# A change to a kernel

A Trainium2 kernel in raw Bass. Each change is traced through the code before it is run; then its result is given, and at the end why.

## The inputs

From the reference program:

~~~python
kernel_name = 'mk_gnn_preln_d4_gnn_r64_5a35c5'
~~~

The reference program's inputs, by name, type and shape:

~~~text
x: float32 [10000, 512]
src: int32 [5000]
dst: int32 [5000]
edge_attr_128: float32 [5000, 128]
edge_type_8: int32 [5000]
edge_weight: float32 [5000]
L0_gnn_W1: float32 [640, 1280]
L0_gnn_b1: float32 [1280]
L0_gnn_W2: float32 [1280, 1280]
L0_gnn_b2: float32 [1280]
L0_gnn_W3: float32 [1792, 640]
L0_gnn_b3: float32 [640]
L0_gnn_W4: float32 [640, 512]
L0_gnn_b4: float32 [512]
L1_gnn_W: float32 [512, 512]
L1_gnn_a_src: float32 [8, 64]
L1_gnn_a_dst: float32 [8, 64]
L1_gnn_et_emb: float32 [8, 8]
L1_gnn_ln_gamma: float32 [512]
L1_gnn_ln_beta: float32 [512]
L2_gnn_W: float32 [512, 512]
L2_gnn_b: float32 [512]
L3_gnn_W_gcn: float32 [512, 128]
L3_gnn_b_gcn: float32 [128]
L3_gnn_W_fc: float32 [512, 128]
L3_gnn_b_fc: float32 [512]
~~~

## The kernel

This version passes the check below. Parts that the changes do not touch are left out, as marked.

~~~python
import concourse.bass as bass
from concourse import mybir
from contextlib import ExitStack
F32 = mybir.dt.float32
F32R = mybir.dt.float32r
I32 = mybir.dt.int32
U32 = mybir.dt.uint32
U16 = mybir.dt.uint16
ALU = mybir.AluOpType
ACT = mybir.ActivationFunctionType
P = 128
NODES = 10000
EDGES = 5000
F = 512
# ... lines 15 to 24 left out
GROUP = 4
# ... lines 26 to 29 left out
NT = 80
# ... lines 31 to 33 left out
ROWS_N = NT * P
ROWS_T = ROWS_E + ET
EPS = 1e-5
XV = F + 2
# ... lines 38 to 55 left out
def layer_norm_std(act, st, eps):
    return act.activation(st["std"][:, :], st["mv"][:, :, 1], ACT.Sqrt, bias=eps[:, 0:1])
def layer_norm_scale(dve, st, steps, base, norm_ready, times=None):
    dve.reciprocal(st["rstd"][:, :], st["std"][:, :]).then_inc(steps, 1)
    dve.wait_ge(steps, base)
    if times is not None:
        dve.tensor_tensor(st["rstd"][:, :], st["rstd"][:, :], times, ALU.mult).then_inc(steps, 1)
        dve.wait_ge(steps, base + 1)
    dve.scalar_tensor_tensor(out=st["shift"][:, :], in0=st["mv"][:, :, 0], scalar=-1.0, in1=st["rstd"][:, :],
                             op0=ALU.mult, op1=ALU.mult).then_inc(norm_ready, 1)
def relu_norm(act, out, x, st, i):
    return act.activation(out, x, ACT.Relu, bias=st["shift"][:, i:i + 1], scale=st["rstd"][:, i:i + 1])
class Core:
# ... lines 69 to 77 left out
    def sem(self, name):
        self.sems.append(self.nc.alloc_semaphore(name))
        return self.sems[-1]
# ... lines 81 to 84 left out
    def stats(self, stack, name):
        return {"go": self.sem(name + "_lngo"), "raw": self.sb(stack, name + "_raw", [P, 2 * GROUP, 6]),
                "mv": self.sb(stack, name + "_mv", [P, 2 * GROUP, 2]),
                "std": self.sb(stack, name + "_std", [P, 2 * GROUP]),
                "rstd": self.sb(stack, name + "_rstd", [P, 2 * GROUP]),
# ... lines 90 to 96 left out
def three(pe, out, a, b, first, last):
    (ah, al), (bh, bl) = a, b
    pe.matmul(out, ah, bh, start=first, stop=False)
    pe.matmul(out, ah, bl, start=False, stop=False)
    return pe.matmul(out, al, bh, start=False, stop=last)
def prepare(nc, core, a, keep, l0):
    sem = core.sem
# ... lines 104 to 112 left out
    x_loaded, ln_step, var_ready, std_ready, norm_ready, x_normed = (sem("a_" + n) for n in ("x", "lnstep", "var", "std", "norm", "xnormed"))
# ... lines 114 to 116 left out
    with ExitStack() as st:
# ... lines 118 to 140 left out
        root = sb("root", [P, NT])
# ... lines 142 to 163 left out
        with nc.Block() as block:
# ... lines 165 to 181 left out
            def _(act):
# ... lines 183 to 201 left out
                act.copy(b2h[:, :, :], over(b2c[:, :].unsqueeze(2), [P, KH, P])).then_inc(b2_hi, 1)
# ... lines 203 to 223 left out
                act.wait_ge(norm_ready, 1)
# ... lines 225 to 228 left out
                act.activation(root[:, :], found[:, :], ACT.Sqrt).then_inc(root_ready, 1)
# ... lines 230 to 251 left out
            def _(dve):
# ... lines 253 to 284 left out
                dve.tensor_tensor(b2l[:, :, :], over(b2c[:, :].unsqueeze(2), [P, KH, P]), b2h[:, :, :].bitcast(F32),
# ... lines 286 to 297 left out
                def body(it, b, more, stat=False):
# ... lines 299 to 305 left out
                    for q, (part, width) in enumerate(((0, P), (1, NT), (2, P), (3, NT))):
                        cols = over(hl[:, part, bass.ds(g * GROUP, GROUP)].unsqueeze(2), [P, GROUP, width])
                        dve.tensor_tensor(onehot[:, q, :, 0:width], over(iota_f[:, 0:width].unsqueeze(1), [P, GROUP, width]),
                                          cols, ALU.is_equal).then_inc(onehot_ready, 1)
                    dve.wait_ge(onehot_ready, g * 6 + 4)
                    for k, v in enumerate((val, val2)):
                        dve.tensor_tensor(rowed[:, :, k * NT:(k + 1) * NT], onehot[:, 3, :, 0:NT],
                                          over(v[:, bass.ds(g * GROUP, GROUP)].unsqueeze(2), [P, GROUP, NT]),
# ... lines 314 to 320 left out
                def factors(types):
                    if 0 in types:
                        step(dve.memset(fac, 1.0))
                    for k in types:
                        step(dve.tensor_scalar(pick[:, :], typ_i[:, :], float(k), None, ALU.is_equal))
                        step(dve.tensor_tensor(term[:, :, :], over(pick[:, :].unsqueeze(2), [P, ET, HEADS]),
                                               over(emb[:, k * HEADS:(k + 1) * HEADS].unsqueeze(1), [P, ET, HEADS]), ALU.mult))
                        step(dve.tensor_tensor(fac, fac, term[:, :, :], ALU.add))
                    if HEADS - 1 in types:
                        step(dve.tensor_tensor(fac, fac, over(wgt[:, :].unsqueeze(2), [P, ET, HEADS]), ALU.mult))
# ... lines 331 to 339 left out
                layer_norm_scale(dve, stt, ln_step, 2 * GROUP + 1, norm_ready)
# ... lines 341 to 349 left out
                step(dve.reciprocal(keep["dis"][:, 0:NT], root[:, :]))
# ... lines 351 to 412 left out
def layer0_edges(nc, core, a, keep, l0, T0):
    sem = core.sem
# ... lines 415 to 418 left out
    ln_step, var_ready, std_ready, norm_ready, h_ready = (sem("b_" + n) for n in ("lnstep", "var", "std", "norm", "h"))
# ... lines 420 to 427 left out
    with ExitStack() as st:
        sb = lambda n, s, d=F32: core.sb(st, "b_" + n, s, d)
        X = l0["X"]
# ... lines 431 to 434 left out
        R = sb("R", [P, GROUP * P])
# ... lines 436 to 448 left out
        with nc.Block() as block:
# ... lines 450 to 479 left out
            def _(act):
                def root(r):
                    act.wait_ge(var_ready, r * 8 + 8)
                    layer_norm_std(act, stt, keep["eps"]).then_inc(std_ready, 1)
                    act.wait_ge(norm_ready, r + 1)
                def norm_rows(first):
                    for i in (first, first + 1):
                        xi = X[:, i // GROUP, i % GROUP, :]
                        relu_norm(act, xi, xi, stt, i).then_inc(h_ready, 1)
# ... lines 489 to 523 left out
                with act.Fori(0, ER) as r:
# ... lines 525 to 528 left out
                    for m in range(KH):
# ... lines 530 to 532 left out
                        if m == 5:
                            root(r)
                        if m >= 6:
                            norm_rows(2 * (m - 6))
# ... lines 537 to 540 left out
            def _(dve):
                dve.memset(ones[:, :], 1.0).then_inc(dve_init, 1)
                dve.wait_ge(dve_init, 1)
                dve.tensor_copy(Yh[:, :, IN:IN + 2], over(ones[:, :].unsqueeze(1), [P, 2, 2])).then_inc(dve_init, 1)
                dve.tensor_scalar(Yl[:, :, IN:IN + 2], over(ones[:, :].unsqueeze(1), [P, 2, 2]), 0.0, None, ALU.mult).then_inc(dve_init, 1)
                dve.memset(carry[:, :], 0.0).then_inc(dve_init, 1)
                def norm(r):
# ... lines 548 to 551 left out
                    layer_norm_scale(dve, stt, ln_step, r * 9 + 9, norm_ready)
# ... lines 553 to 560 left out
                def build_match(r, b):
                    dve.wait_ge(sum_ready, r * 8 + 4 * b)
                    g = r * 8 + 4 * b
                    dve.tensor_tensor(match[:, :, :], rows16[:, bass.ds(g * P, GROUP * P)].rearrange("p (j q) -> p j q", q=P),
                                      over(keep["dst"][:, bass.ds(g, GROUP)].unsqueeze(2), [P, GROUP, P]),
                                      ALU.is_equal).then_inc(match_ready, 1)
                def sums(r, t):
                    dve.wait_ge(carry_ready, r * 16 + (2 * t + 2))
                    dve.reciprocal(inv[:, :], s[:, 1, HALF:HALF + 1]).then_inc(cnt_inv, 1)
# ... lines 570 to 608 left out
            def _(pe):
# ... lines 610 to 619 left out
                            mm = pe.transpose(tp[:, k % 2, j * P:(j + 1) * P], rows, keep["ident"][:, :])
                        mm.then_inc(tp_ready, 1)
                def first(r, b, m):
                    k = 10 * b + m
                    pe.wait_ge(hid_hi, r * 20 + max(k - 1, 0))
                    for c in range(KI):
                        if m == 0:
                            pe.wait_ge(tp_free, r * 10 + (5 * b + c + 1 + 2))
                        mm = three(pe, hid[:, m % 2, :],
                                   (l0["W1h"][:, c, m * P:(m + 1) * P], l0["W1l"][:, c, m * P:(m + 1) * P]),
                                   (hTh[:, c, :], hTl[:, c, :]), c == 0, c == KI - 1)
                    mm.then_inc(hid_ready, 1)
                def second(r, b, j):
                    t = 4 * b + j
                    nr, nb, during = turn_plan(r, t)
                    for h in range(2):
                        pe.wait_ge(y_out[h], r * 8 + t)
                        for k in range(KH):
                            if j == 0 and h == 0:
                                pe.wait_ge(hid_lo, r * 20 + (10 * b + k + 1))
                            w = slice(h * HALF, (h + 1) * HALF)
                            mm = three(pe, y[:, h, 0:HALF], (Rh[:, k, j * P:(j + 1) * P], Rl[:, k, j * P:(j + 1) * P]),
                                       (l0["W23h"][:, k, w], l0["W23l"][:, k, w]), k == 0, k == KH - 1)
                        mm.then_inc(y_ready[h], 1)
                        transpose(nr, nb, during[h:h + 1])
                    if j:
                        sum_runs(r, t - 1)
                def turn(r, more):
                    for m in range(2, KH):
                        first(r, 0, m)
                    for j in range(GROUP):
                        second(r, 0, j)
                    for m in range(KH):
                        first(r, 1, m)
                        if m == 1:
                            sum_runs(r, 3)
                    for j in range(GROUP):
                        second(r, 1, j)
                    if more:
                        for m in range(2):
                            first(r + 1, 0, m)
                    sum_runs(r, 7)
                def sum_runs(r, t):
                    pe.wait_ge(row_ready, r * 8 + (t + 1))
                    pe.wait_ge(match_ready, r * 2 + (t // 4 + 1))
                    pe.wait_ge(sum_scaled, r * 16 + 2 * t)
                    pe.wait_ge(carry_ready, r * 16 + 2 * t)
                    for h in range(2):
                        w = slice(h * HALF, h * HALF + SW[h])
                        pe.matmul(s[:, h, 0:SW[h]], match[:, t % 4, :], Yh[:, t % 2, w], start=True, stop=False)
                        mm = pe.matmul(s[:, h, 0:SW[h]], match[:, t % 4, :], Yl[:, t % 2, w], start=False, stop=True)
                    mm.then_inc(sum_ready, 1)
                pe.sem_inc(tp_free, 2)
                pe.sem_inc(h_ready, 2 * GROUP)
                transpose(0, 0, range(KI))
                for m in range(2):
                    first(0, 0, m)
                with nc.Fori(0, ER - 1, engines=[pe.engine], hint_back_edge=True) as r:
                    turn(r, True)
                turn(ER - 1, False)
Z_SLOT = ((0, 1), (2, 3), (4,), ())
def layer0_nodes(nc, core, a, keep, T0, x1):
    sem = core.sem
    w3_loaded, w_loaded, w_hi, w_lo, init = sem("c_w3"), sem("c_w"), sem("c_whi"), sem("c_wlo"), sem("c_init")
    x_loaded = [sem("c_x0"), sem("c_x1")]
    res_loaded = [sem("c_r0"), sem("c_r1")]
    run_loaded = [sem("c_g0"), sem("c_g1")]
    idx_staged, go, res_ready = sem("c_idx"), sem("c_go"), sem("c_res")
    ln_step, var_ready, std_ready, norm_ready, h_ready = (sem("c_" + n) for n in ("lnstep", "var", "std", "norm", "h"))
# ... lines 689 to 695 stand in the diff
    with ExitStack() as st:
        sb = lambda n, s, d=F32: core.sb(st, "c_" + n, s, d)
        X = sb("X", [P, 2, GROUP, F])
        XB = sb("XB", [P, 2, GROUP, XV])
        G = sb("G", [P, 2, GROUP, IN])
        idx = sb("idx", [P, GT], I32)
        stt = core.stats(st, "c")
        one = core.stats(st, "c1")
        hTh, hTl = sb("hTh", [P, 2, KF, GROUP * P], F32R), sb("hTl", [P, 2, KF, GROUP * P], F32R)
        U = sb("U", [P, 2, GROUP, IN])
        R = sb("R", [P, 2, GROUP * P])
        zh, zl = sb("zh", [P, 2, KI, GROUP * P], F32R), sb("zl", [P, 2, KI, GROUP * P], F32R)
        W3h, W3l = sb("W3h", [P, KF, IN], F32R), sb("W3l", [P, KF, IN], F32R)
        W4h, W4l = sb("W4h", [P, KI, F], F32R), sb("W4l", [P, KI, F], F32R)
        b3, b4 = sb("b3", [P, KI]), sb("b4", [P, F])
        tp = core.ps(st, "c_tp_ps", [P, 2, 512])
        u = core.ps(st, "c_u_ps", [P, 4, 512])
        o = core.ps(st, "c_o_ps", [P, 2, 512])
        W3raw = U[:, 0, :, :]
        W4raw = U[:, 1, :, :].rearrange("p j n -> p (j n)").rearrange("p (k n) -> p k n", k=KI)
        with nc.Block() as block:
            @block.sync
            def _(sp):
                def load(g, b):
                    sp.dma_start(X[:, b, :, :], group_rows(a["x"], g, F)).then_inc(x_loaded[b], 16)
                def load_last(buf, b, sems):
                    for p, n in LAST:
                        at = (NG - 1) * GROUP * P + p * GROUP
                        sp.dma_start(buf[p:p + n, b, :, 0:F], a["x"][at:at + n * GROUP, :].rearrange("(p j) f -> p j f", p=n)
                                     ).then_inc(sems[b], 16)
                def residual(g, b):
                    sp.dma_start(XB[:, b, :, 0:F], group_rows(a["x"], g, F)).then_inc(res_loaded[b], 16)
                def store(r, g, b):
                    sp.wait_ge(x1_ready, r * 2 + (b + 1))
                    sp.dma_start(group_rows(x1, g, XV), XB[:, b, :, :]).then_inc(stored[b], 16)
                for b in range(2):
                    load(b, b)
                sp.dma_start(W3raw, a["L0_gnn_W3"][0:F, :].rearrange("(k p) n -> p k n", p=P)).then_inc(w3_loaded, 16)
                sp.dma_start(W4raw, a["L0_gnn_W4"].rearrange("(k p) n -> p k n", p=P)).then_inc(w_loaded, 16)
                sp.dma_start(b3[:, :], a["L0_gnn_b3"].rearrange("(k p) -> p k", p=P),
                             allow_slow_non_contiguous=True).then_inc(w_loaded, 16)
                sp.dma_start(b4[:, :], a["L0_gnn_b4"].rearrange("(o n) -> o n", o=1).broadcast_to([P, F])).then_inc(w_loaded, 16)
                sp.wait_ge(init, 2)
                with sp.Fori(0, NR - 2) as r:
                    sp.wait_ge(tp_ready, r * TPR + 2 * KF)
                    for b in range(2):
                        load(r * 2 + (2 + b), b)
                    for b in range(2):
                        sp.wait_ge(stored[b], r * 16)
                        residual(r * 2 + b, b)
                    for b in range(2):
                        store(r, r * 2 + b, b)
                for r in (NR - 2, NR - 1):
                    sp.wait_ge(tp_ready, r * TPR + 2 * KF)
                    for b in range(2):
                        if r == NR - 1:
                            load(b, b)
                        elif b:
                            load_last(X, b, x_loaded)
                        else:
                            load(2 * r + 2, b)
                    for b in range(2):
                        sp.wait_ge(stored[b], 16 * r)
                        if r == NR - 1 and b:
                            load_last(XB, b, res_loaded)
                        else:
                            residual(2 * r + b, b)
                    for b in range(2):
                        store(r, 2 * r + b, b)
                for b in range(2):
                    sp.wait_ge(stored[b], 16 * NR)
                    sp.wait_ge(x_loaded[b], 16 * (NR + 1) + 16 * b)
            @block.gpsimd
            def _(pool):
                pool.memset(G[:, :, :, :], 0.0).then_inc(init, 1)
                pool.memset(XB[:, 1, :, :], 0.0).then_inc(init, 1)
                pool.wait_ge(w_loaded, 48)
                pool.wait_ge(init, 2)
                def round_(r, late):
                    pool.tensor_copy(idx[:, :], keep["slot"][:, bass.ds(r * GT, GT)]).then_inc(idx_staged, 1)
                    pool.wait_ge(idx_staged, r + 1)
                    pool.wait_ge(u_out, r * (2 * GT) + 4)
                    pool.sem_inc(go, 1)
                    for i in range(GT):
                        pool.indirect_dma_start(G[:, i // GROUP, i % GROUP, :], None, T0[:, :],
                                                bass.IndirectOffsetOnAxis(idx[:, i:i + 1], 0),
                                                bounds_check=ROWS_E - 1, oob_is_err=False).then_inc(run_loaded[i // GROUP], 16)
                    for b in range(2):
                        pool.wait_ge(res_loaded[b], r * 16 + (16 + late * b))
                        pool.tensor_tensor(XB[:, b, :, 0:F], XB[:, b, :, 0:F], over(b4[:, :].unsqueeze(1), [P, GROUP, F]),
                                           ALU.add).then_inc(res_ready, 1)
                    for b in range(2):
                        pool.wait_ge(run_loaded[b], r * 64 + 64)
                    pool.sem_inc(go, 1)
                with pool.Fori(0, NR - 1) as r:
                    round_(r, 0)
                round_(NR - 1, 16)
            @block.scalar
            def _(act):
# ... lines 795 to 806 stand in the diff
                def turned_rows(r, chunks):
                    for k in chunks:
                        act.wait_ge(tp_ready, r * TPR + (k + 1))
                        act.copy(hTh[:, k // KF, k % KF, :], tp[:, k % 2, :]).then_inc(hT_hi, 1)
                def hidden(r, b, chunks):
                    for c in chunks:
                        k = 2 * KF + KI * b + c
                        act.wait_ge(o_ready, r * GT)
                        act.wait_ge(tp_ready, r * TPR + (k + 1))
                        act.activation(R[:, k % 2, :], tp[:, k % 2, :], ACT.Relu, bias=b3[:, c:c + 1]).then_inc(z_hi, 1)
# ... lines 817 to 837 stand in the diff
            def _(dve):
                def stats(r, late, first):
                    if first % GROUP == 0:
                        b = first // GROUP
# ... lines 842 to 852 stand in the diff
                    for k in chunks:
                        dve.wait_ge(hT_hi, r * (2 * KF) + (k + 1))
                        dve.tensor_tensor(hTl[:, k // KF, k % KF, :], tp[:, k % 2, :], hTh[:, k // KF, k % KF, :].bitcast(F32),
                                          ALU.subtract).then_inc(tp_free, 1)
                def hidden(r, b, chunks):
                    for c in chunks:
                        k = KI * b + c
                        dve.wait_ge(z_hi, r * (4 * KI) + (2 * k + 2))
                        dve.tensor_tensor(zl[:, b, c, :], R[:, k % 2, :], zh[:, b, c, :].bitcast(F32),
                                          ALU.subtract).then_inc(tp_free, 1)
                def add_run(r, b, j):
                    t = GROUP * b + j
                    if j == 0:
                        dve.wait_ge(run_loaded[b], r * 64 + 64)
                    dve.wait_ge(u_ready, r * GT + (t + 1))
                    for h in range(2):
                        w = slice(h * HALF, (h + 1) * HALF)
                        dve.scalar_tensor_tensor(out=U[:, b, j, w], in0=G[:, b, j, w],
                                                 scalar=keep["has"][:, bass.ds(r * GT + t, 1)],
                                                 in1=u[:, 2 * (t % 2) + h, 0:HALF], op0=ALU.mult, op1=ALU.add
                                                 ).then_inc(u_out, 1)
                def add_residual(r, b, j):
                    t = GROUP * b + j
                    if j == 0:
                        dve.wait_ge(res_ready, r * 2 + (b + 1))
                    dve.wait_ge(o_ready, r * GT + (t + 1))
                    dve.tensor_tensor(XB[:, b, j, 0:F], o[:, t % 2, :], XB[:, b, j, 0:F], ALU.add).then_inc(o_out, 1)
                def stats1(r, b, j):
                    t = GROUP * b + j
# ... lines 882 to 896 stand in the diff
                    for j in range(GROUP):
                        add_run(r, 0, j)
                    for j in range(GROUP):
# ... lines 900 to 927 stand in the diff
                split_on_dve(dve, W4raw, W4h[:, :, :], W4l[:, :, :], w_hi, 2, w_lo)
                with dve.Fori(0, NR - 2) as r:
                    round_(r, 0)
                for r in (NR - 2, NR - 1):
                    round_(r, 16)
            @block.tensor
            def _(pe):
                def transpose(r, k, source):
                    pe.wait_ge(tp_free, r * TPR + (k + 1))
                    for j in range(GROUP):
                        mm = pe.transpose(tp[:, k % 2, j * P:(j + 1) * P], source(j), keep["ident"][:, :])
                    mm.then_inc(tp_ready, 1)
                def turn_rows(r, chunks):
                    for k in chunks:
                        b, c = k // KF, k % KF
                        if c == 0:
                            pe.wait_ge(h_ready, r * GT + (GROUP * b + GROUP))
                        transpose(r, k, lambda j: X[:, b, j, c * P:(c + 1) * P])
                def turn_sums(r, b, chunks):
                    for c in chunks:
                        pe.wait_ge(u_out, r * (2 * GT) + (2 * GROUP * (b + 1) + 4))
                        transpose(r, 2 * KF + KI * b + c, lambda j: U[:, b, j, c * P:(c + 1) * P])
                def first(r, b, j):
                    t = GROUP * b + j
                    if j == 0:
                        pe.wait_ge(tp_free, r * TPR + (KF * b + KF + 2))
                    pe.wait_ge(u_out, r * (2 * GT) + (2 * t + 2))
                    for h in range(2):
                        w = slice(h * HALF, (h + 1) * HALF)
                        for c in range(KF):
                            mm = three(pe, u[:, 2 * (t % 2) + h, 0:HALF],
                                       (hTh[:, b, c, j * P:(j + 1) * P], hTl[:, b, c, j * P:(j + 1) * P]),
                                       (W3h[:, c, w], W3l[:, c, w]), c == 0, c == KF - 1)
                    mm.then_inc(u_ready, 1)
                def second(r, b, j):
                    t = GROUP * b + j
                    if j == 0:
                        pe.wait_ge(tp_free, r * TPR + (2 * KF + KI * b + KI + 2))
                    pe.wait_ge(o_out, r * GT + (t + 1))
                    pe.wait_ge(w_lo, 2)
                    for c in range(KI):
                        mm = three(pe, o[:, t % 2, :], (zh[:, b, c, j * P:(j + 1) * P], zl[:, b, c, j * P:(j + 1) * P]),
                                   (W4h[:, c, :], W4l[:, c, :]), c == 0, c == KI - 1)
                    mm.then_inc(o_ready, 1)
                pe.sem_inc(tp_free, 2)
                pe.sem_inc(u_out, 4)
                pe.sem_inc(o_out, 2)
                turn_rows(0, range(2 * KF))
                pe.wait_ge(w_lo, 1)
                with pe.Fori(0, NR) as r:
                    for j in range(GROUP):
                        first(r, 0, j)
                    for j in range(GROUP):
                        first(r, 1, j)
                        turn_sums(r, 0, Z_SLOT[j])
                    for j in range(GROUP):
                        second(r, 0, j)
                        turn_sums(r, 1, Z_SLOT[j])
                    for j in range(GROUP):
                        second(r, 1, j)
                        turn_rows(r + 1, (2 * j, 2 * j + 1))
def layer1_messages(nc, core, a, keep, x1, msg, logit):
    sem = core.sem
    w_loaded, w_hi, w_lo, diag_set = sem("d_w"), sem("d_whi"), sem("d_wlo"), sem("d_diag")
    proj_ready = sem("d_proj")
    idx_staged, go = sem("d_idx"), sem("d_go")
    x_loaded = [[sem(f"d_x{b}{n}") for n in ("src", "dst")] for b in range(2)]
    h_ready = sem("d_h")
    tp_ready, tp_free, hT_hi = sem("d_tp"), sem("d_tpfree"), sem("d_hThi")
    m_ready, m_out = sem("d_m"), [sem("d_mo0"), sem("d_mo1")]
# ... lines 998 to 1000 left out
    with ExitStack() as st:
        sb = lambda n, s, d=F32: core.sb(st, "d_" + n, s, d)
        X = sb("X", [P, 2, 2, GROUP, XV])
# ... lines 1004 to 1017 left out
        with nc.Block() as block:
# ... lines 1019 to 1029 left out
            def _(pool):
                pool.memset(diag[:, :, :, :], 0.0).then_inc(diag_set, 1)
                def gather(g, b, before, turned):
# ... lines 1033 to 1041 left out
                    for i in range(2 * GROUP):
                        pool.indirect_dma_start(X[:, b, i // GROUP, i % GROUP, :], None, x1[:, :],
# ... lines 1044 to 1056 left out
            def _(act):
                def norm_rows(b, q, rows, loaded):
                    act.wait_ge(x_loaded[b][q], loaded)
                    for j in rows:
                        x = X[:, b, q, j, 0:F]
                        act.activation(x, x, ACT.Relu, bias=X[:, b, q, j, F + 1:F + 2],
                                       scale=X[:, b, q, j, F:F + 1]).then_inc(h_ready, 1)
# ... lines 1064 to 1076 left out
                for q in range(2):
                    norm_rows(0, q, range(GROUP), 64)
# ... lines 1079 to 1082 left out
                with act.Fori(0, ER) as r:
                    for b in range(2):
# ... lines 1085 to 1088 left out
                        norm_rows(1 - b, 0, (0,), loaded)
                        message(g, 1)
                        norm_rows(1 - b, 0, (1,), loaded)
                        turned(g, b, 1, (2,), g)
                        norm_rows(1 - b, 0, (2,), loaded)
                        turned(g, b, 1, (3,), g)
                        norm_rows(1 - b, 0, (3,), loaded)
# ... lines 1096 to 1102 left out
                        norm_rows(1 - b, 1, range(GROUP), loaded)
# ... lines 1104 to 1200 left out
def head_matrix(dve, keep, heads):
    return dve.tensor_tensor(heads[:, :, :], over(keep["heads"][:, :].unsqueeze(1), [P, ET, ET]),
                             over(keep["dst"][:, 0:ET].unsqueeze(2), [P, ET, ET]), ALU.is_equal)
def layer1_softmax(nc, core, a, keep, logit, match):
    sem = core.sem
# ... lines 1206 to 1208 left out
    with ExitStack() as st:
# ... lines 1210 to 1217 left out
        with nc.Block() as block:
# ... lines 1219 to 1241 left out
            def _(dve):
                dve.memset(same[:, 0:1], 0).then_inc(same_ready, 1)
                dve.memset(same[:, ROWS_E:ROWS_E + 1], 0).then_inc(same_ready, 1)
                for g in range(EG):
                    w = slice(g * GROUP, (g + 1) * GROUP)
                    dve.tensor_tensor(match[:, w, :], keep["rows"][:, g * (GROUP * P):(g + 1) * (GROUP * P)].rearrange("p (j q) -> p j q", q=P),
                                      over(keep["dst"][:, w].unsqueeze(2), [P, GROUP, P]), ALU.is_equal).then_inc(built, 1)
# ... lines 1249 to 1259 left out
def layer1_sums(nc, core, a, keep, msg, prob, match, T1):
    sem = core.sem
# ... lines 1262 to 1266 left out
    with ExitStack() as st:
# ... lines 1268 to 1277 left out
        with nc.Block() as block:
# ... lines 1279 to 1297 left out
            def _(pool):
                pool.wait_ge(init, 1)
                with pool.Fori(0, EG) as g:
                    for j in range(GROUP):
# ... lines 1302 to 1304 left out
                        pool.tensor_tensor(Y[:, j, :, 0:F].rearrange("p o (h d) -> p (o h) d", d=HD),
                                           msg[:, bass.ds(t, 1), 0:F].rearrange("p o (h d) -> p (o h) d", d=HD),
                                           over(prob[:, bass.ds(t, 1), :].rearrange("p o h -> p (o h)").unsqueeze(2), [P, HEADS, HD]),
# ... lines 1308 to 1310 left out
            def _(dve):
# ... lines 1312 to 1317 left out
                def normed(out, acc, n, rows):
                    dve.tensor_scalar(den[0:rows, :], acc[0:rows, 1, GW:GW + HEADS], 1e-10, None, ALU.add).then_inc(den_step, 1)
                    dve.wait_ge(den_step, n * 2 + 1)
                    dve.reciprocal(inv[0:rows, :], den[0:rows, :]).then_inc(den_step, 1)
                    dve.wait_ge(den_step, n * 2 + 2)
                    dve.tensor_tensor(out.rearrange("p (a h d) -> p a h d", a=2, d=HD),
                                      acc[0:rows, :, 0:GW].rearrange("p a (h d) -> p a h d", d=HD),
                                      over(inv[0:rows, :].rearrange("p (a h) -> p a h", a=2).unsqueeze(3), [rows, 2, half, HD]),
# ... lines 1326 to 1331 left out
                def group(g, last):
                    for j in range(GROUP):
                        if j < GROUP - 2:
                            split(g, j + 2)
                        elif not last:
# ... lines 1337 to 1374 left out
def layer1_nodes(nc, core, a, keep, x1, T1, x2):
    sem = core.sem
# ... lines 1377 to 1382 left out
    z_step, z_var, z_std, z_norm, n_ready = (sem("nz_" + n) for n in ("step", "var", "std", "norm", "n"))
    res_ready, times_gamma, summed = sem("n_res"), sem("n_gamma"), sem("n_sum")
    o_step, o_var, o_std, out_ready = (sem("no_" + n) for n in ("step", "var", "std", "out"))
    stored = [sem("n_st0"), sem("n_st1")]
    with ExitStack() as st:
        sb = lambda n, s, d=F32: core.sb(st, "n_" + n, s, d)
        X = sb("X", [P, RX, GROUP, XV])
# ... lines 1390 to 1399 left out
        def wide(v):
            return over(v[:, :].unsqueeze(1), [P, GROUP, F])
        with nc.Block() as block:
            @block.sync
            def _(sp):
                def load(g):
                    sp.dma_start(X[:, g % RX, :, :], group_rows(x1, g, XV)).then_inc(x_loaded[g % RX], 16)
# ... lines 1407 to 1445 left out
            def _(act):
                def present(g):
                    if g >= 2:
                        act.wait_ge(z_ready, GROUP * (g - 2) + GROUP)
                    for j in range(GROUP):
                        t = g * GROUP + j
                        act.activation(D[:, g % 2, j, :], keep["ident"][:, :], ACT.Identity,
                                       scale=keep["has"][:, t:t + 1]).then_inc(d_ready, 1)
                def norm1(g, rows):
                    act.wait_ge(x_loaded[g % RX], 16 * (g // RX + 1))
                    for j in rows:
                        x = X[:, g % RX, j, :]
                        act.activation(H[:, g % 2, j, :], x[:, 0:F], ACT.Relu, bias=x[:, F + 1:F + 2],
                                       scale=x[:, F:F + 1]).then_inc(h_ready, 1)
                def root(g, s, var, std):
                    act.wait_ge(var, GROUP * g + GROUP)
                    act.activation(s["std"][:, both(g)], s["mv"][:, both(g), 1], ACT.Sqrt, bias=keep["eps"][:, 0:1]).then_inc(std, 1)
                def norm2(g):
# ... lines 1464 to 1466 left out
                    for j in range(GROUP):
                        i = GROUP * (g % 2) + j
                        act.activation(N[:, g % 2, j, :], z[:, i, :], ACT.Identity, bias=two["shift"][:, i:i + 1],
                                       scale=two["rstd"][:, i:i + 1]).then_inc(n_ready, 1)
# ... lines 1471 to 1473 left out
                root(0, two, z_var, z_std)
                norm2(0)
                for g in range(NG):
                    if g:
                        root(g - 1, three_, o_var, o_std)
# ... lines 1479 to 1481 left out
                    if g + 1 < NG:
                        root(g + 1, two, z_var, z_std)
# ... lines 1484 to 1487 left out
                root(NG - 1, three_, o_var, o_std)
            @block.vector
            def _(dve):
# ... lines 1491 to 1499 left out
                def scale2(g):
                    n = both(g)
                    dve.wait_ge(z_std, g + 1)
                    dve.reciprocal(two["rstd"][:, n], two["std"][:, n]).then_inc(z_step, 1)
                    dve.wait_ge(z_step, 5 * g + 5)
                    dve.scalar_tensor_tensor(out=two["shift"][:, n], in0=two["mv"][:, n, 0], scalar=-1.0, in1=two["rstd"][:, n],
# ... lines 1506 to 1515 left out
                def stats3(g):
                    dve.tensor_copy(O[:, g % 2, :, F:F + 2], over(keep["dis"][:, GROUP * g:GROUP * g + GROUP].unsqueeze(2), [P, GROUP, 2])
# ... lines 1518 to 1525 left out
                def scale3(g):
                    n = both(g)
                    dve.wait_ge(o_std, g + 1)
                    dve.reciprocal(three_["rstd"][:, n], three_["std"][:, n]).then_inc(o_step, 1)
                    dve.wait_ge(o_step, 7 * g + 6)
                    dve.tensor_tensor(O[:, g % 2, :, F + 2:F + 3], three_["rstd"][:, n].unsqueeze(2),
                                      keep["dis"][:, GROUP * g:GROUP * g + GROUP].unsqueeze(2), ALU.mult).then_inc(o_step, 1)
# ... lines 1533 to 1561 left out
def layer2_edges(nc, core, a, keep, x2, match, T2):
    sem = core.sem
# ... lines 1564 to 1571 left out
    with ExitStack() as st:
        sb = lambda n, s, d=F32: core.sb(st, "f_" + n, s, d)
        X = sb("X", [P, ET, XW])
# ... lines 1575 to 1582 left out
        with nc.Block() as block:
# ... lines 1584 to 1601 left out
            def _(act):
                def norm_row(t):
                    act.wait_ge(masked, t // GROUP + 1)
                    act.activation(X[:, t, 0:F], X[:, t, 0:F], ACT.Relu, bias=X[:, t, F + 3:XW],
                                   scale=X[:, t, F + 2:F + 3]).then_inc(h_ready, 1)
# ... lines 1607 to 1670 left out
def layer2_nodes(nc, core, a, keep, x2, T2, x3, out):
    sem = core.sem
# ... lines 1673 to 1677 left out
    norm_ready, h_ready = sem("g_norm"), sem("g_h")
# ... lines 1679 to 1684 left out
    with ExitStack() as st:
        sb = lambda n, s, d=F32: core.sb(st, "g_" + n, s, d)
        X = sb("X", [P, RING, GROUP, XW])
# ... lines 1688 to 1711 left out
        with nc.Block() as block:
# ... lines 1713 to 1744 left out
            def _(pool):
# ... lines 1746 to 1760 left out
                def body(it, u):
# ... lines 1762 to 1766 left out
                    pool.tensor_tensor(B[:, u % 2, :, :], O[:, u % 2, :, :], over(const[:, :].unsqueeze(1), [P, GROUP, F]),
# ... lines 1768 to 1773 left out
            def _(act):
                def norm_rows(it, u, rows):
                    act.wait_ge(norm_ready, it * RING + (u + 1))
                    for j in rows:
                        if not (isinstance(it, int) and it == 0 and u == 0 and j < 2):
                            act.wait_ge(a_ready, it * 16 + (4 * u + j - 1))
                        act.activation(H[:, j % 2, :], X[:, u, j, 0:F], ACT.Relu, bias=sc[:, u % 2, j, 1:2],
                                       scale=sc[:, u % 2, j, 0:1]).then_inc(h_ready, 1)
# ... lines 1782 to 1786 left out
                def body(it, u):
# ... lines 1788 to 1794 left out
                    if norm:
                        norm_rows(*two, (0, 1))
                        norm_rows(*two, (2,))
# ... lines 1798 to 1800 left out
                    if norm:
                        norm_rows(*two, (3,))
                for u in range(2):
                    norm_rows(0, u, range(GROUP))
# ... lines 1805 to 1809 left out
            def _(dve):
                def scale(it, u):
                    dve.wait_ge(x_loaded[u], it * 16 + 16)
                    dve.tensor_tensor(sc[:, u % 2, :, :], X[:, u, :, F + 2:XW],
                                      over(keep["dis"][:, bass.ds((it * RING + u) * GROUP, GROUP)].unsqueeze(2), [P, GROUP, 2]),
                                      ALU.mult).then_inc(norm_ready, 1)
# ... lines 1816 to 1848 left out
                def body(it, u):
# ... lines 1850 to 1852 left out
                    if norm:
                        scale(*two)
# ... lines 1855 to 1878 left out
                for u in range(2):
                    scale(0, u)
# ... lines 1881 to 1922 left out
def layer3_edges(nc, core, a, keep, x3, match, out):
    sem = core.sem
# ... lines 1925 to 1927 left out
    ln_step, var_ready, std_ready, norm_ready, h_ready = (sem("h_" + n) for n in ("lnstep", "var", "std", "norm", "h"))
# ... lines 1929 to 1938 left out
    with ExitStack() as st:
        sb = lambda n, s, d=F32: core.sb(st, "h_" + n, s, d)
        X = sb("X", [P, ET, F])
# ... lines 1942 to 1968 left out
        with nc.Block() as block:
# ... lines 1970 to 2019 left out
            def _(act):
                def root(g, b):
                    act.wait_ge(var_ready, g * 4 + 4)
                    act.activation(stt["std"][:, both(b)], stt["mv"][:, both(b), 1], ACT.Sqrt, bias=keep["eps"][:, 0:1]).then_inc(std_ready, 1)
                def norm_rows(g, b, rows):
                    act.wait_ge(norm_ready, g + 1)
                    for j in rows:
                        relu_norm(act, H[:, b, j, :], X[:, bass.ds(g * GROUP + j, 1), :].rearrange("p o f -> p (o f)"),
                                  stt, GROUP * b + j).then_inc(h_ready, 1)
# ... lines 2029 to 2036 left out
                def body(g, b, turn, norm):
# ... lines 2038 to 2043 left out
                    if norm:
                        root(g + 2, b)
                        norm_rows(g + 2, b, (0, 1))
                    if turn:
                        messages(g + 1)
                    if norm:
                        norm_rows(g + 2, b, (2, 3))
                for g in range(2):
                    root(g, g)
                    norm_rows(g, g, range(GROUP))
# ... lines 2054 to 2062 left out
            def _(dve):
# ... lines 2064 to 2066 left out
                def mean(g, b):
                    dve.wait_ge(ln_step, g * 5 + 4)
                    dve.sem_inc(stt["go"], 1)
                    for i in range(GROUP * b, GROUP * b + GROUP):
                        dve.bn_aggr(stt["mv"][:, i, :], stt["raw"][:, i, :]).then_inc(var_ready, 1)
                def scale(g, b):
                    n = both(b)
                    dve.wait_ge(std_ready, g + 1)
                    dve.reciprocal(stt["rstd"][:, n], stt["std"][:, n]).then_inc(ln_step, 1)
                    dve.wait_ge(ln_step, g * 5 + 5)
                    dve.scalar_tensor_tensor(out=stt["shift"][:, n], in0=stt["mv"][:, n, 0], scalar=-1.0, in1=stt["rstd"][:, n],
                                             op0=ALU.mult, op1=ALU.mult).then_inc(norm_ready, 1)
# ... lines 2079 to 2081 left out
                def weigh(g):
                    dve.wait_ge(y_ready, g + 1)
                    dve.wait_ge(y_read, g)
                    dve.tensor_tensor(Y[:, :, :], y[:, :].rearrange("p (j d) -> p j d", d=D),
                                      over(keep["wgt"][:, bass.ds(g * GROUP, GROUP)].unsqueeze(2), [P, GROUP, D]),
# ... lines 2087 to 2092 left out
                def body(g, b, turn, norm):
# ... lines 2094 to 2099 left out
                    if norm:
                        mean(g + 2, b)
                    dve.wait_ge(sum_hi, g + 1)
                    dve.tensor_tensor(Sl[:, :], sT[:, :], Sh[:, :].bitcast(F32), ALU.subtract).then_inc(sum_lo, 1)
                    if norm:
                        scale(g + 2, b)
# ... lines 2106 to 2115 left out
                for g in range(2):
# ... lines 2117 to 2119 left out
                    mean(g, g)
                    scale(g, g)
# ... lines 2122 to 2195 left out
def program(nc, a, out, stop_after=9):
    core = Core(nc)
    with core.whole:
# ... lines 2199 to 2212 left out
        x1 = table("x1", ROWS_N, XV, 2)
# ... lines 2214 to 2224 left out
        if stop_after >= 2:
            core.run(layer0_nodes, a, keep, T0, x1)
        with ExitStack() as m:
            match = core.sb(m, "match", [P, ET, P], F32R)
            if stop_after >= 3:
                with ExitStack() as w:
                    msg = core.sb(w, "msg", [P, ET, F + HEADS])
                    logit = core.sb(w, "logit", [P, ET, HEADS])
                    core.run(layer1_messages, a, keep, x1, msg, logit)
                    core.run(layer1_softmax, a, keep, logit, match)
                    core.run(layer1_sums, a, keep, msg, logit, match, T1)
            if stop_after >= 4:
                core.run(layer1_nodes, a, keep, x1, T1, x2)
# ... lines 2238 to 2263 left out
    after = np.concatenate([nxt[1:, :ET], nxt[1:2, 1:]])
    after[0] = dw[0]
# ... lines 2266 to 2293 left out
~~~

## The check

Each version is built for the chip and then run in the instruction-level simulator with its race detector on. The run must end, and the outputs must be finite and agree with the reference within bounds. A version can fail by a data race, a semaphore race, a deadlock, NaN or inf, wrong values, a read of memory that it has not written, or a refusal by the build. The simulator fills memory that was never written with NaN and refuses most reads of bytes that still belong to an earlier tile. The race detector takes semaphore waits and drains, with what follows from them, as order. Queue order serves between TensorE's matmuls and transposes, except in the row-tile case below; on another engine it does not order a compute instruction's write after an earlier compute instruction's read, whatever the distance. It also counts as data races, when nothing orders them, two engines on one PSUM bank and 32-partition quadrant, reads included; two matmuls from different row tiles of one tiling mode into one bank and quadrant; and two Pool instructions in which different Q7 cores both read or both write the same 16 partitions, the cores being counted from each operand's start partition. A wait on an engine's compute instruction covers its earlier compute instructions. Most reads of SBUF or PSUM bytes last written under another tensor's name are refused, padding included.

## Change 1, to the kernel above

~~~diff
--- before.py
+++ after.py
@@ -689,7 +689,7 @@
     tp_ready, tp_free, hT_hi = sem("c_tp"), sem("c_tpfree"), sem("c_hThi")
     u_ready, u_out, z_hi = sem("c_u"), sem("c_uout"), sem("c_zhi")
     o_ready, o_out = sem("c_o"), sem("c_oout")
-    out_step, var1_ready, std1_ready, x1_ready = (sem("c1_" + n) for n in ("step", "var", "std", "x1"))
+    out_step, var1_ready, std1_ready, rstd1_ready, x1_ready = (sem("c1_" + n) for n in ("step", "var", "std", "rstd", "x1"))
     stored = [sem("c_st0"), sem("c_st1")]
     TPR = 2 * (KF + KI)
     GT = 2 * GROUP
@@ -795,12 +795,12 @@
                 def root(r):
                     act.wait_ge(var_ready, r * GT + GT)
                     layer_norm_std(act, stt, keep["eps"]).then_inc(std_ready, 1)
-                    act.wait_ge(norm_ready, r + 1)
                 def root1(r, b):
                     n = slice(GROUP * b, GROUP * b + GROUP)
                     act.wait_ge(var1_ready, r * GT + (GROUP * b + GROUP))
                     act.activation(one["std"][:, n], one["mv"][:, n, 1], ACT.Sqrt, bias=keep["eps"][:, 0:1]).then_inc(std1_ready, 1)
-                def norm_rows(first):
+                def norm_rows(r, first):
+                    act.wait_ge(norm_ready, r + 1)
                     for i in (first, first + 1):
                         x = X[:, i // GROUP, i % GROUP, :]
                         relu_norm(act, x, x, stt, i).then_inc(h_ready, 1)
@@ -817,21 +817,22 @@
                         act.activation(zh[:, b, c, :], tp[:, k % 2, :], ACT.Relu, bias=b3[:, c:c + 1]).then_inc(z_hi, 1)
                 root(0)
                 for i in range(GROUP):
-                    norm_rows(2 * i)
+                    norm_rows(0, 2 * i)
                 split_on_act(act, W3raw, W3h[:, :, :], w3_loaded, 16, w_hi)
                 turned_rows(0, range(2 * KF))
                 split_on_act(act, W4raw, W4h[:, :, :], w_loaded, 48, w_hi)
                 with act.Fori(0, NR) as r:
                     for j in range(GROUP):
                         hidden(r, 0, Z_SLOT[j])
+                    root(r + 1)
                     for j in range(GROUP):
                         hidden(r, 1, Z_SLOT[j])
-                        if j == 0:
-                            root(r + 1)
-                        norm_rows(2 * j)
+                        if j:
+                            norm_rows(r + 1, 2 * j - 2)
+                    norm_rows(r + 1, 2 * GROUP - 2)
                     for j in range(GROUP):
                         turned_rows(r + 1, (2 * j, 2 * j + 1))
-                        if j == 0:
+                        if j == 1:
                             root1(r, 0)
                     root1(r, 1)
             @block.vector
@@ -842,11 +843,12 @@
                         dve.wait_ge(x_loaded[b], r * 16 + (16 + late * b))
                     for i in (first, first + 1):
                         dve.bn_stats(stt["raw"][:, i, :], X[:, i // GROUP, i % GROUP, :]).then_inc(ln_step, 1)
-                def scale(r):
+                def mean(r):
                     dve.wait_ge(ln_step, r * 9 + GT)
                     dve.sem_inc(stt["go"], 1)
                     for i in range(GT):
                         dve.bn_aggr(stt["mv"][:, i, :], stt["raw"][:, i, :]).then_inc(var_ready, 1)
+                def scale(r):
                     dve.wait_ge(std_ready, r + 1)
                     layer_norm_scale(dve, stt, ln_step, r * 9 + 9, norm_ready)
                 def turned_rows(r, chunks):
@@ -882,15 +884,15 @@
                     dve.wait_ge(o_out, r * GT + (t + 1 + 2))
                     dve.bn_stats(one["raw"][:, t, :], XB[:, b, j, 0:F]).then_inc(out_step, 1)
                 def mean1(r, b):
-                    dve.wait_ge(out_step, r * 10 + (5 * b + 4))
+                    dve.wait_ge(out_step, r * GT + (GROUP * b + GROUP))
                     dve.sem_inc(one["go"], 1)
                     for i in range(GROUP * b, GROUP * b + GROUP):
                         dve.bn_aggr(one["mv"][:, i, :], one["raw"][:, i, :]).then_inc(var1_ready, 1)
                 def scale1(r, b):
                     n = slice(GROUP * b, GROUP * b + GROUP)
                     dve.wait_ge(std1_ready, r * 2 + (b + 1))
-                    dve.reciprocal(XB[:, b, :, F:F + 1], one["std"][:, n].unsqueeze(2)).then_inc(out_step, 1)
-                    dve.wait_ge(out_step, r * 10 + (5 * b + 5))
+                    dve.reciprocal(XB[:, b, :, F:F + 1], one["std"][:, n].unsqueeze(2)).then_inc(rstd1_ready, 1)
+                    dve.wait_ge(rstd1_ready, r * 2 + (b + 1))
                     dve.scalar_tensor_tensor(out=XB[:, b, :, F + 1:F + 2], in0=one["mv"][:, n, 0:1], scalar=-1.0,
                                              in1=XB[:, b, :, F:F + 1], op0=ALU.mult, op1=ALU.mult).then_inc(x1_ready, 1)
                 def round_(r, late):
@@ -900,28 +902,31 @@
                         add_run(r, 1, j)
                         hidden(r, 0, Z_SLOT[j])
                         stats(r + 1, late, 2 * j)
-                    for j in range(GROUP):
+                    mean(r + 1)
+                    for j in range(GROUP):
+                        add_residual(r, 0, j)
                         if j == 0:
                             scale(r + 1)
-                        add_residual(r, 0, j)
+                        else:
+                            stats1(r, 0, j - 1)
                         hidden(r, 1, Z_SLOT[j])
-                        if j:
-                            stats1(r, 0, j - 1)
                     for j in range(GROUP):
                         add_residual(r, 1, j)
                         if j == 0:
                             stats1(r, 0, GROUP - 1)
-                            mean1(r, 0)
+                        else:
+                            stats1(r, 1, j - 1)
                         turned_rows(r + 1, (2 * j, 2 * j + 1))
                         if j == 0:
+                            mean1(r, 0)
+                        elif j == 1:
                             scale1(r, 0)
-                        else:
-                            stats1(r, 1, j - 1)
                     stats1(r, 1, GROUP - 1)
                     mean1(r, 1)
                     scale1(r, 1)
                 for i in range(GROUP):
                     stats(0, 0, 2 * i)
+                mean(0)
                 scale(0)
                 split_on_dve(dve, W3raw, W3h[:, :, :], W3l[:, :, :], w_hi, 1, w_lo)
                 turned_rows(0, range(2 * KF))
~~~

### Trace

1. Hunks, in order.
 - Semaphore line: a fifth semaphore, `rstd1_ready` (name "c1_rstd"), joins the four "c1_" ones.
 - ACT helpers: `root` loses `wait_ge(norm_ready, r + 1)`; `norm_rows` gains `r` and that wait.
 - ACT main: `root(r + 1)` moves between `hidden(r, 0)` and `hidden(r, 1)`; the row norms run one slot later; `root1(r, 0)` moves from after turned rows 0,1 to after 2,3.
 - DVE: `scale` splits into `mean` (`bn_aggr`, `var_ready`) and `scale` (`std_ready`, `norm_ready`).
 - DVE `mean1`/`scale1`: `out_step` counts only `stats1`; the reciprocal increments `rstd1_ready`.
 - DVE `round_`: new order of `mean`, `scale`, `add_residual`, `stats1`, `mean1`, `scale1`; the prologue gains `mean(0)`.
 No tile, bank or shape changes.

2. The new name. The generator yields five semaphores for five targets. Could "c1_rstd" clash with the tensor that `core.stats(st, "c1")` names "c1_rstd"? The passing kernel already has semaphore "c1_std" beside tensor "c1_std", and that builds, so the two kinds of name do not collide. One more semaphore brings this stage to about 36.

3. `out_step` counts. `stats1` increments eight times a round. `mean1(r, b)` waits for `r * GT + (GROUP * b + GROUP)`, with GT 8. Round 0: the third loop issues `stats1(0,0,0..2)` at j=1,2,3; the fourth loop at j=0 issues `stats1(0,0,3)`, making 4, then `mean1(0,0)` waits 4. `stats1(0,1,0..2)` run at j=1,2,3 and `stats1(0,1,3)` after the loop, making 8; `mean1(0,1)` waits 8. Round 5: 44 and 48. No `stats1` of half 1 precedes `mean1(r,0)`, so the value names one set of increments. `rstd1_ready` goes 1, 2 per round and is waited for at `r * 2 + (b + 1)`. Counts agree.

4. `ln_step` counts. Eight `bn_stats` and one reciprocal make 9. `mean(r)` waits `r*9+8`, `layer_norm_scale` waits `r*9+9`. Prologue: 8 from `stats(0,...)`, `mean(0)` passes at 8, `scale(0)` brings 9. In round 0, `stats(1,...)` reaches 17, `mean(1)` waits 17, `scale(1)` waits 18. Closed.

5. Does `mean(r+1)` overwrite `stt["mv"]` while round r is still reading it? The readers are ACT's Sqrt and DVE's `in0=st["mv"][:, :, 0]`. The Sqrt is behind `std_ready, r + 1`, which DVE waits on in `scale(r)`. The second read increments `norm_ready`; a later DVE write needs that completion seen, because DVE queue order does not count. ACT waits `norm_ready` in `norm_rows`, increments `h_ready`; PE waits for it and raises `tp_ready`; ACT copies and raises `hT_hi`; DVE waits `hT_hi` in `turned_rows(r, ...)`, all before `mean(r+1)`. The chain holds for round 0 through the prologue's `turned_rows(0, range(2 * KF))`.

6. `raw`, `std`, `rstd`, `shift`. `stats(r+1)` rewriting `raw` follows the `bn_aggr` of r through `var_ready`, `root(r)`, and DVE's wait on `std_ready`. ACT's `root(r+1)` rewrites `std`; the reciprocal of round r precedes the `norm_ready` increment, and ACT waited for that in `norm_rows(r, ...)` before any `turned_rows(r, ...)`. So moving that wait out of `root` leaves it ahead of the next `root`. `scale(r+1)` rewrites `rstd` and `shift`, read by `relu_norm` of round r; it waits `std_ready` r+2, raised by a `root` issued after those reads, and a wait on an engine's compute instruction covers its earlier compute instructions. For the other direction, each `norm_rows(r + 1, ...)` waits for `norm_ready` r+2 before reading `shift` and `rstd`. No race.

7. The `one` buffers. `stats1(r+1)` overwrites `raw` after `bn_aggr` of r: `var1_ready`, `root1`, `std1_ready`, DVE's wait in `scale1`. `bn_aggr` of r+1 overwrites `one["mv"]` after the last instruction of `scale1(r, b)` read it: `x1_ready`, SP's store, `stored[b]`, `residual`, `res_loaded`, Pool's add, `res_ready`, and DVE's wait at j == 0 of `add_residual(r+1, b, 0)`. That is before `mean1(r+1, b)`. `one["std"]` is rewritten by `root1(r+1,b)` after `var1_ready`, which follows DVE's completed reciprocal. The columns `XB[:, b, :, F:F+2]` are rewritten after the same `res_ready` chain, hence after the store read them.

8. Is the `XB` reciprocal visible to the next instruction? `scale1` waits `rstd1_ready` `r*2+(b+1)` between them, which the Trainium skill requires since a DRAIN does not make such a read safe. At b=1 the old count is `r*2+1`, so the wait is real. The store waits `x1_ready`, after all residual adds of its half. Closed.

9. Deadlock, first half of round 0. DVE's second loop needs `z_hi` from ACT `hidden(0,0)`, which comes before `root(1)` on ACT. DVE then issues `mean(1)`, giving `var_ready` 16; ACT `root(1)` waits 16 and raises `std_ready` 2. DVE `add_residual(0,0,0)` needs `o_ready` 1: PE `second(0,0,0)` waits `tp_free` 2*4+5+2 = 15, met by 2 initial, 8 row chunks and 5 of `hidden(0,0)`. Then `scale(1)` finds `std_ready` 2. With `Z_SLOT` counts, PE's sum chunks 13 and 14 need `tp_free` 14 and 15, present; chunk 15 needs 16, from DVE `hidden(0,1,(0,1))` after `scale(1)`. ACT runs those two chunks without waiting for `norm_ready`, and chunks 2,3 before `norm_rows(1,0)`. `second(0,0,2)` needs `o_out` 3, from `add_residual(0,0,0)` plus the initial 2. No cycle.

10. Deadlock, second half. `add_residual(0,1,0)` needs `second(0,1,0)`: `tp_free` 20, met once all of `hidden(0,1)` is done. `turn_rows(1,(0,1))` needs `h_ready` 12, from ACT's norms, which need `norm_ready` 2 from `scale(1)`, already issued. DVE `turned_rows(1,(0,1))` follows ACT's copies; `mean1(0,0)` brings `var1_ready` to 4. At j=1, `second(0,1,1)` needs `o_out` 6 (`add_residual(0,0,3)`); chunk 2 needs `tp_free` 21, from chunk 0. ACT copies chunks 2,3, then `root1(0,0)` waits 4, already coming; DVE finishes its chunks 2,3 and only then waits `std1_ready` 1. ACT's chunk 4 copy sits after `root1(0,0)`, which depends on nothing later. `root1(0,1)` comes after all eight copies and `mean1(0,1)` after all eight subtractions. No cycle.

11. Last trips. Round NR-1 still calls `mean(NR)`, `scale(NR)`, `root(NR)` and the norms of the dummy loads; PE's `turn_rows(NR, ...)` and SP's `load(b, b)` / loads of NR-2 stand as before, with DVE's `round_` passing `late` only to `stats`. ACT's `Fori(0, NR)` and DVE's NR-2 plus 2 rounds match. The final SP wait is `stored[b]` 16*NR, fed by `x1_ready` 2*NR. The run ends.

12. PSUM. `add_residual` still waits `o_ready` before reading `o[t%2]`, and PE waits `o_out` before rewriting that bank. `tp` banks still pass from PE to ACT to DVE by semaphores. Moving `add_residual` ahead of `scale` alters no bank partner. Values: same arithmetic on the same operands.

13. Weighing. No fault was found. The riskiest new access is the earlier `bn_aggr` write to `stt["mv"]` in `mean(r + 1)`; it is closed by DVE's `wait_ge(hT_hi, r * (2 * KF) + (k + 1))`, reached through `norm_ready`. The forecast is a pass, with residual doubt only over the left-out semaphore helpers.

Verdict before the run: it passes the check (chance of passing: 92 in 100).

### Result

The version passed the check.

## Why change 1 passed

A near version failed with a data race:

~~~text
RaceCondition: Single-core race (core 0)
READ(c_XB) without proper synchronization with prior op WRITE(c_XB) which is DVE instruction #779, but this READ is only synchronized with DVE instructions through #776.
Prior Instruction I-4743 : DVE Reciprocal wait:S[c1_std]>=R[DVE_tmp_4658] out=[dt.float32@c_XB_set+512:[[4112, 128], [514, 4]]] in=[dt.float32@c1_std_set:[[8, 128], [1, 4]]]  update:S[c1_step]++1
[cut]
~~~

From that version to this one:

~~~diff
--- before.py
+++ after.py
@@ -690,5 +690,5 @@
     u_ready, u_out, z_hi = sem("c_u"), sem("c_uout"), sem("c_zhi")
     o_ready, o_out = sem("c_o"), sem("c_oout")
-    out_step, var1_ready, std1_ready, x1_ready = (sem("c1_" + n) for n in ("step", "var", "std", "x1"))
+    out_step, var1_ready, std1_ready, rstd1_ready, x1_ready = (sem("c1_" + n) for n in ("step", "var", "std", "rstd", "x1"))
     stored = [sem("c_st0"), sem("c_st1")]
     TPR = 2 * (KF + KI)
@@ -885,5 +885,5 @@
                     dve.bn_stats(one["raw"][:, t, :], XB[:, b, j, 0:F]).then_inc(out_step, 1)
                 def mean1(r, b):
-                    dve.wait_ge(out_step, r * 10 + (5 * b + 4))
+                    dve.wait_ge(out_step, r * GT + (GROUP * b + GROUP))
                     dve.sem_inc(one["go"], 1)
                     for i in range(GROUP * b, GROUP * b + GROUP):
@@ -892,6 +892,6 @@
                     n = slice(GROUP * b, GROUP * b + GROUP)
                     dve.wait_ge(std1_ready, r * 2 + (b + 1))
-                    dve.reciprocal(XB[:, b, :, F:F + 1], one["std"][:, n].unsqueeze(2)).then_inc(out_step, 1)
-                    dve.wait_ge(out_step, r * 10 + (5 * b + 5))
+                    dve.reciprocal(XB[:, b, :, F:F + 1], one["std"][:, n].unsqueeze(2)).then_inc(rstd1_ready, 1)
+                    dve.wait_ge(rstd1_ready, r * 2 + (b + 1))
                     dve.scalar_tensor_tensor(out=XB[:, b, :, F + 1:F + 2], in0=one["mv"][:, n, 0:1], scalar=-1.0,
                                              in1=XB[:, b, :, F:F + 1], op0=ALU.mult, op1=ALU.mult).then_inc(x1_ready, 1)
~~~

The easiest place to break is `scale1(r, 0)`. Its `scalar_tensor_tensor` reads `XB[:, b, :, F:F + 1]` just after the reciprocal writes it on the same engine. The change moves `scale1(r, 0)` behind `stats1(r, 1, 0)`.

In the near version both increment `out_step`. In round 0, four `stats1` of half 0 give 4, `stats1(0, 1, 0)` gives 5, and the reciprocal gives 6. The wait `r * 10 + (5 * b + 5)` asks for 5, so it passes without the reciprocal. The message agrees: the write is the Reciprocal, #779, with `update:S[c1_step]++1`, and the read is ordered only through #776. #776 is likely that `bn_stats`, with the two subtractions of `turned_rows` between. The reader is cut from the message and is likely the `scalar_tensor_tensor`.

In this version only the reciprocal increments `rstd1_ready`. `dve.wait_ge(rstd1_ready, r * 2 + (b + 1))` therefore needs that very write, and `out_step` counts eight `stats1` a round. In the original kernel `scale1(r, 0)` preceded `stats1(r, 1, 0)`, so the fifth increment was the reciprocal.

The deciding rule, that queue order does not make this read safe, stands in the message and in the Trainium skill's warning that DRAIN does not.

The trace in hindsight. The forecast was right. Steps 3 and 8 decided it: `out_step` now counts only `stats1`, and `rstd1_ready` counts only reciprocals.

Step 13 is false where it calls the `bn_aggr` write new and earlier: before the change it already stood right after the second loop, as the first part of `scale(r + 1)`, and only the `std_ready` wait and what follows it moved, behind `add_residual(r, 0, 0)`. Step 11 is inexact: SP's last wait for each half is on `x_loaded[b]`, after the one on `stored[b]`; the change touches neither. Recounted: 36 semaphores, `out_step` 40+4 and 40+8 in round 5, `tp_free` 15 and 20, `h_ready` 12, `o_out` 6.

Step 13 named the `bn_aggr` write to `stt["mv"]` as riskiest; the near version instead failed at the read step 8 had closed. Step 13's doubt over left-out helpers is settled for the simulator; a chip run is not run.

To carry over. When a reorder puts another increment of a shared semaphore ahead of the one a same-engine wait is meant for, recount which instruction brings the semaphore to the awaited value; a separate semaphore for the awaited write keeps the count tied to it.
